# A change to a kernel

A Trainium2 kernel in raw Bass. Each change is traced through the code before it is run; then its result is given, and at the end why.

## The inputs

From the reference program:

~~~python
kernel_name = 'mk_vit_tower_cls_d2_tok_img768_r4_fc6875'
~~~

The reference program's inputs, by name, type and shape:

~~~text
x: float32 [8, 1, 256, 256]
cls_tok: float32 [1, 1, 192]
L0_tok_w: float32 [192, 1024]
L0_tok_b: float32 [192]
L0_attn_Wq: float32 [192, 192]
L0_attn_Wk: float32 [192, 192]
L0_attn_Wv: float32 [192, 192]
L0_attn_Wo: float32 [192, 192]
L0_ffn_w_fc: float32 [192, 6144]
L0_ffn_w_proj: float32 [6144, 192]
L0_ffn_w_gate: float32 [192, 8]
L1_attn_w_qkv: float32 [576, 192]
L1_attn_b_qkv: float32 [576]
L1_attn_w_proj: float32 [192, 192]
L1_attn_b_proj: float32 [192]
L1_ffn_router_w: float32 [16, 192]
L1_ffn_w1: float32 [192, 3072]
L1_ffn_w2: float32 [3072, 192]
~~~

## The kernel

This version passes the check below. Parts that the changes do not touch are left out, as marked.

~~~python
from contextlib import ExitStack
import concourse.bass as bass
from concourse import mybir
F32 = mybir.dt.float32
BF16 = mybir.dt.bfloat16
F32R = mybir.dt.float32r
I32 = mybir.dt.int32
ALU = mybir.AluOpType
ACT = mybir.ActivationFunctionType
X = mybir.AxisListType.X
XY = mybir.AxisListType.XY
B, D, PATCH = 8, 192, 64
S = PATCH + 1
KC, DC = 2, 96
DM = 2 * (D - 128)
NT = 5
HALF = 4 * S
NH, HD, HC = 12, 16, 6
TOKK = 8
EPS = 1e-5
HT = 128
MAGIC = 12582912.0
QMAX, SMIN = 255.0, 1e-8
# ... lines 24 to 29 left out
TWICE = 2 * 12
SLOT = 32
def build(nc, t):
    with ExitStack() as ctx:
        def sb(name, shape, dt=F32):
            return ctx.enter_context(nc.sbuf_tensor(name, shape, dt))
        def sem(name):
            return ctx.enter_context(nc.semaphore(name))
        PB = [ctx.enter_context(nc.psum_tensor(f"bank{i}", [128, 512], F32)) for i in range(8)]
        class Area:
            def __init__(self, name, words):
                self.raw, self.at, self.words = sb(name, [128, words]), 0, words
            def take(self, p, shape):
                n = 1
                for d in shape:
                    n *= d
                assert self.at + n <= self.words
                flat = self.raw[0:p, self.at:self.at + n]
                self.at += n
                names = "abcd"[:len(shape)]
                return flat.rearrange(f"p ({' '.join(names)}) -> p {' '.join(names)}", **dict(zip(names[1:], shape[1:])))
# ... lines 51 to 54 left out
        patches, w_tok = embed_in[:, :, 0:B * PATCH], embed_in[:, :, B * PATCH:]
        tok_bias = sb("tok_bias", [128, D])
        score_area = Area("score_area", ROWS * S)
        attn1_area = Area("attn1_area", 3 * KC * B * S + B * D + 2 * B * S + 8 * D)
        hidden_area = Area("hidden_area", ROWS * S)
        w_l0 = score_area.take(DC, [4, KC, D])
        w_gate0 = sb("w_gate0", [128, KC, E0])
        w_gate1 = sb("w_gate1", [128, KC, E1])
        ident = sb("ident", [128, 128])
# ... lines 64 to 67 left out
        xn = sb("xn", [128, NT, 128 + DM])
        xt = sb("xt", [128, KC, B * S])
        bn6 = sb("bn6", [128, NT, 6])
        mv = sb("mv", [128, NT, 2])
        var_eps = sb("var_eps", [128, NT])
        std = sb("std", [128, NT])
        rstd = sb("rstd", [128, NT])
        newton = sb("newton", [128, NT])
        shift = sb("shift", [128, NT])
# ... lines 77 to 84 stand in the diff
        rsum = sb("rsum", [128, NT])
        rinv = sb("rinv", [128, NT])
        left = sb("left", [128, NT, E1])
        comb0 = sb("comb0", [128, NT, E0])
        comb1 = sb("comb1", [128, NT, E1])
        raw_area = Area("raw_area", 2 * (KC * T0 * HT + T0 * D))
        fc_raw = raw_area.take(128, [2, KC, T0 * HT])
        pj_raw = raw_area.take(128, [2, T0, D])
# ... lines 93 to 110 left out
        row_pick = sb("row_pick", [128, E0 + E1])
        zeros = sb("zeros", [128, HALF], BF16)
        comb_dram = [nc.dram_tensor(f"comb{y}_dram", (n, B * S), F32).ap() for y, n in enumerate((E0, E1))]
        fold = sb("fold", [128, DM // 2])
        wq_raw = attn1_area.take(DC, [8, D])
        wq_amax = sb("wq_amax", [DC, 8])
        wq_scale = sb("wq_scale", [DC, 8])
        wq_inv = sb("wq_inv", [DC, 8])
        wq_int = score_area.take(DC, [8, D])
        w_qkv_t = sb("w_qkv_t", [DC, KC, 6 * DC], F32R)
        w_proj_t = sb("w_proj_t", [DC, KC, D], BF16)
        b_qkv = sb("b_qkv", [DC, 6])
        b_proj = sb("b_proj", [128, D])
        proj_scale = sb("proj_scale", [128, D])
# ... lines 125 to 168 left out
        def col(name, n=1):
# ... lines 170 to 172 left out
            at, w = columns[name]
            return c[:, at:at + w]
        def colp(name, p, i=0):
            at, _ = columns[name]
            return c[0:p, at + i:at + i + 1]
# ... lines 178 to 181 left out
        for name in ("exp_t", "exp_r", "exp_g", "exp_f", "s2", "s2_inv", "s2_z", "s2_lo", "s2_hi", "ratio"):
            col(name, 3)
        tok_in = [sem(f"tok_in{k}") for k in range(TOKK)]
# ... lines 185 to 190 stand in the diff
        raw_in = [sem(f"raw_in{s}") for s in range(2)]
        w_hi_done = [sem(f"w_hi_done{s}") for s in range(2)]
        w_lo_done = [sem(f"w_lo_done{s}") for s in range(2)]
        dve_done = sem("dve_done")
        act_done = sem("act_done")
        tok_mm = sem("tok_mm")
        ident_ready = sem("ident_ready")
        mv_ready = sem("mv_ready")
# ... lines 199 to 206 left out
        xt_dve = sem("xt_dve")
        pair_mm = sem("pair_mm")
# ... lines 209 to 221 stand in the diff
        gate_turn = sem("gate_turn")
        soft_in = sem("soft_in")
# ... lines 224 to 242 left out
        h_done = sem("h_done")
        wint_ready = sem("wint_ready")
        wint_t_mm = sem("wint_t_mm")
        wint_t_ready = sem("wint_t_ready")
# ... lines 247 to 300 left out
        def cls_cols(cols):
            return pairs(cols)[:, :, 0:2 * S:2 * S - 1]
        def patch_at(b):
            return 1 if b % 2 == 0 else 0
        def half(fm, kc, n):
            return fm[:, kc, 4 * n:4 * n + 4, :]
# ... lines 307 to 314 left out
        def rows(i):
            return 128 if i < 4 else B
        CHUNKS = [(0, 14), (14, 26), (26, 38), (38, 50)]
        TURN_BANKS = [(1, 2), (3, 0), (1, 2), (3, 0)]
# ... lines 319 to 321 left out
        SUMS = [2, 3, 4, 5]
# ... lines 323 to 330 left out
        LOAD_TILES = [T0] * E0 + [4] * 6
        LOADS = len(LOAD_TILES)
# ... lines 333 to 341 left out
        def entries_of(y, x):
            order = ENTRIES[y]
            at = order.index(("h", x))
            return order[at - 1:at + 1] if TILES[y][x].first and TILES[y][x].made else order[at:at + 1]
        def first_tile(y, turn):
            return next(x for x, tile in enumerate(TILES[y]) if tile.turn == turn)
# ... lines 348 to 350 left out
        def tiles_to(y, load):
            return sum(LOAD_TILES[E0 * y:load + 1])
        K_HEADS_ACT = (4, 5)
        block = ctx.enter_context(nc.Block())
        @block.sync
# ... lines 356 to 362 stand in the diff
            for s in range(2):
                load(s, t["fc0"][s], t["pj0"][s], T0)
            def comb_to_dram(y):
                sp.wait_ge(comb_t_ready, 2 * (y + 1))
                sp.dma_start(comb_dram[y], comb_t[0:(E0, E1)[y], :]).then_inc(comb_out, 16)
                sp.wait_ge(comb_out, 16 * (y + 1))
            def token_weights(y, turn):
                if turn >= 4:
                    sp.wait_ge(weighted[y], 2 * first_tile(y, turn - 3))
                row = TILES[y][first_tile(y, turn)].expert
                sp.dma_start(tok_w[turn % 4], comb_dram[y][row].partition_broadcast(128)).then_inc(tok_w_in[turn % 4], 16)
            def load0(n):
                sp.wait_ge(w_lo_done[n % 2], 4 * (n // 2))
                load(n % 2, t["fc0"][n], t["pj0"][n], T0)
            def load1(n):
                sp.wait_ge(w_lo_done[n % 2], 4 * ((E0 + n) // 2))
                if n == 1:
                    sp.wait_ge(pv_cls_mm, 1)
                    sp.wait_ge(e_ready, len(CHUNKS))
# ... lines 382 to 397 left out
            for b in range(B):
                lo = (b % 2) * PATCH
                if b % 4 == 0:
                    sp.wait_ge(h_done, 4 + b // 4)
                sp.dma_start(t["out"][b, 1:S, :], h[lo:lo + PATCH, b // 2, :]).then_inc(out_done, 16)
            sp.wait_ge(h_done, 6)
            sp.dma_start(t["out"][:, 0, :], h[0:B, 4, :]).then_inc(out_done, 16)
# ... lines 405 to 426 stand in the diff
                ones = v_pairs[64 * parity:64 * parity + 64, :, parity::2, :, HD:HD + 1]
                pool.memset(ones, 1.0).then_inc(v1_ones, 1)
            pool.wait_ge(sum_act, 2)
            pool.wait_ge(sum_dve, 2)
            pool.wait_ge(v1_ones, 2)
# ... lines 432 to 438 stand in the diff
                        pool.tensor_tensor(v_last[:, i, q::2, b, 0:HD], v_raw[:, 2 * i + b], own[:, q::2].broadcast_to([LR, HC, HD]),
                                           ALU.mult).then_inc(v_last_ready, 1)
                pool.tensor_scalar(v_last[:, i, :, :, HD], own.broadcast_to([LR, NH, 2]), 1.0, 0.0, ALU.mult,
# ... lines 442 to 444 left out
            pool.tensor_scalar(sc[:, a:z, :], sc[:, a:z, :], col("alpha"), MAGIC, ALU.mult, ALU.add).then_inc(last_t_ready, 1)
            for n, (a, z) in enumerate(CHUNKS[:-1]):
# ... lines 447 to 450 left out
        def _(pe):
            def wait_xt(r):
                pe.wait_ge(xt_act, 4 * (r + 1))
                pe.wait_ge(xt_dve, 2 * (r + 1))
            def transpose_x(r):
                for i in range(NT):
# ... lines 457 to 459 left out
                    for j in range(KC):
                        at = (i % 2) * 256 + j * 128 if i < 4 else j * B
# ... lines 462 to 465 left out
            def fill(n, bank=7):
                for _ in range(n):
                    pe.matmul(PB[bank][:, 0:HALF], zeros[:, 0:128], zeros[:], start=True, stop=True, skip_group_check=True)
# ... lines 469 to 471 left out
            def mm_kc(out, lhs, rhs):
                for kc in range(KC):
                    last = pe.matmul(out, lhs(kc), rhs(kc), start=(kc == 0), stop=(kc == KC - 1))
                return last
            def gate(r, w, n):
                wait_xt(r)
                pe.wait_ge(gates_in, 48)
                for m in range(2):
                    mm_kc(PB[3 + m][0:n, 0:HALF], lambda kc: w[0:(128, DM // 2)[kc], kc, 0:n],
                          lambda kc: xt[0:(128, DM // 2)[kc], kc, m * HALF:(m + 1) * HALF]).then_inc(gate_mm, 1)
# ... lines 482 to 487 left out
            def split3(out, lhs, rhs, start, stop):
                for n, (a, b) in enumerate(((0, 0), (0, 1), (1, 0))):
                    mm = pe.matmul(out, lhs[a], rhs[b], start=start and n == 0, stop=stop and n == 2,
                                   skip_group_check=True)
                return mm
            def comb_turn(layer, n_exp):
                pe.wait_ge(comb_ready, layer + 1)
                for i in range(NT):
                    n = rows(i)
                    out = PB[2][0:n_exp, i * 128:(i + 1) * 128] if i < 4 else PB[3][0:n_exp, 0:B]
                    last = pe.transpose(out, (comb0, comb1)[layer][0:n, i, :], ident[0:n, 0:n])
                last.then_inc(comb_mm, 1)
# ... lines 500 to 509 stand in the diff
                tiles = TILES[y]
                def entry(kind, x):
                    k = ENTRIES[y].index((kind, x))
                    if kind == "h" and tiles[x].j == 0:
                        pe.wait_ge(w_lo_done[tiles[x].slot], 4 * (tiles[x].load // 2) + 2)
                    for n in range(2):
                        if k >= 2:
                            pe.wait_ge(entry_out[y], 2 * k - 3 + n)
                        out, tok = PB[PAIRS[k % 2][n]][:, 0:HALF], slice(n * HALF, (n + 1) * HALF)
                        if kind == "w":
                            e = tiles[first_tile(y, x)].expert + (0, E0)[y]
                            mm = pe.matmul(out, row_pick[:, e:e + 1].broadcast_to([128, 128]), comb_t[:, tok],
                                           start=True, stop=True)
                        else:
# ... lines 524 to 526 left out
                            pe.matmul(out, fc_hi[:, s, 1, cols], x_mix[:, tok], start=False, stop=False,
                                      skip_group_check=True)
                            mm = pe.matmul(out, fc_lo[:, s, 1, cols], x_mix[:, tok], start=False,
                                           stop=True, skip_group_check=True)
                        mm.then_inc(entry_mm[y], 1)
                def project(x):
# ... lines 533 to 535 left out
                    for n in range(2):
# ... lines 537 to 540 left out
                        for part, hidden in enumerate((hid_hi, hid_lo)):
                            mm = pe.matmul(PB[SUMS[2 + n]][:, 0:HALF], pj_tails[:, s, j],
                                           hidden[:, x % 3, tok], start=x == 0 and part == 0, stop=part == 1,
                                           skip_group_check=True)
# ... lines 545 to 555 left out
            def turn_back(layer):
                for i in range(NT):
# ... lines 558 to 560 left out
                    out, at = PB[(0, 1, 6)[i // 2]][0:rows(i)], (i % 2) * D
                    pe.transpose(out[:, at:at + 128], tile_tokens(xt, 0, i), ident[:])
                    last = pe.matmul(out[:, at + 128:at + D], tile_tokens(xt, 1, i), fold[:], start=True, stop=True)
                    if i % 2 or i == 4:
                        last.then_inc(back_mm, 1)
            def statistics(r, stat, n, p):
                pe.wait_ge(stat_ready, r + 1)
                pe.transpose(PB[6][0:n, 0:p], stat, ident[0:p, 0:p]).then_inc(stat_t, 1)
# ... lines 569 to 590 stand in the diff
            for j in range(KC):
                for n in range(2):
                    mm_kc(PB[2 * j + n][0:DC, 0:HALF], lambda kc: w_qk[:, kc, j * DC:(j + 1) * DC],
# ... lines 594 to 633 stand in the diff
            for j in range(6):
                for n in range(2):
# ... lines 636 to 641 stand in the diff
                                           x[0:DC, kc, n * HALF:(n + 1) * HALF], start=kc + part == 0, stop=kc + part == 2)
                    mm.then_inc(qkv_mm, 1)
            statistics(0, stat_q[:].rearrange("p a j -> p (a j)"), 12, DC)
            def turn_v():
                own = [ident_bf[0:DC, 0:DC].rearrange("p (h q d) -> p h q d", q=2, d=HD)[:, :, q] for q in range(2)]
                pe.wait_ge(v_int_ready, 1)
                pe.wait_ge(ident_ready, 1)
                for n in range(2):
                    for what in range(3):
                        bank = PB[2 * what + n]
                        for b in range(4 * n, 4 * n + 4):
                            for kc in range(KC):
                                v = qkv_int[:, 4 + kc, b, :]
                                if what == 0:
                                    at = (b % 4) * D + kc * DC
                                    last = pe.transpose(bank[:, :].bitcast(BF16)[0:S, at:at + DC], v, ident_bf[0:DC, 0:DC])
                                elif what == 1:
                                    at = ((b % 4) * KC + kc) * (DC // 2)
                                    pe.matmul(bank[0:64, at:at + DC // 2], v[:, 1:S], own[0], start=True, stop=True)
                                    last = pe.matmul(bank[64:128, at:at + DC // 2], v[:, 0:S - 1], own[1], start=True, stop=True)
                                else:
                                    at = ((b % 4) * KC + kc) * (DC // 2)
# ... lines 664 to 669 left out
            for b in range(B):
                lo = SLOT * (b % 4)
# ... lines 672 to 676 left out
            for i in range(4):
                for kc in range(KC):
# ... lines 679 to 681 left out
                    bank = PB[2 + g % 6]
                    for b in (2 * i, 2 * i + 1):
                        lo = (b % 2) * PATCH
# ... lines 685 to 690 left out
            def turn_rows(c):
# ... lines 692 to 702 left out
                for g, bank in enumerate(TURN_BANKS[c]):
                    for k in ((0, 1, 2, 3), (4, 5))[g]:
                        at = (k % 4) * 128
# ... lines 706 to 723 left out
            def times_v_cls():
                for b in range(B):
                    for kc in range(KC):
                        at = (2 * b + kc) * TWICE
# ... lines 728 to 745 left out
            for i in range(4):
                for kc in range(KC):
                    at = (i % 2) * 256 + kc * 128
# ... lines 749 to 760 left out
            fill(46, 1)
            pe.wait_ge(mv_ready, 4)
            fill(14, 1)
            transpose_x(3)
            fill(4)
            gate(3, w_gate1, E1)
            wait_split_x(3)
            ffn(1, E1)
# ... lines 769 to 784 stand in the diff
                                   bias=shift[:, i:i + 1]).then_inc(xn_act, 1)
                    if r % 2:
                        act.activation(xn[:, i, D:], h[:, i, 128:D], ACT.Identity, scale=rstd[:, i:i + 1],
                                       bias=shift[:, i:i + 1]).then_inc(xn_act, 1)
                act.wait_ge(xt_mm, NT * r + 2)
                p = chunk_rows(r)
                for j in range(KC):
                    src = PB[0][0:p, :].rearrange("p (i j q) -> p i j q", i=2, j=2)[:, :, j]
                    act.activation(xt_patches(r, j, 0), src, ACT.Copy).then_inc(xt_act, 1)
                act.wait_ge(xt_mm, NT * r + 5)
                for j in range(KC):
                    to = (xt[:, j, 512:520].rearrange("p (i b) -> p i b", b=2) if r % 2
                          else cls_cols(xt[0:DC, j, :]))
                    act.activation(to, PB[2][0:p, j * B:(j + 1) * B].rearrange("p (i b) -> p i b", b=2),
                                   ACT.Copy).then_inc(xt_act, 1)
                if r:
                    act.wait_ge(xt_act, 4 * (r + 1))
                    act.wait_ge(xt_dve, 2 * (r + 1))
                    act.activation(xt_hi[0:p, 0, :], xt[0:p, 0, :], ACT.Copy).then_inc(xhi_ready, 1)
                    if r % 2:
                        k = DM // 2
                        act.activation(xt_hi[k:DM, 1, :], xt[k:DM, 1, :], ACT.Copy).then_inc(xhi_ready, 1)
                        act.activation(x_mix[0:k, :], xt[0:k, 1, :], ACT.Copy).then_inc(xhi_ready, 1)
                    else:
                        act.activation(xt_hi[0:p, 1, :], xt[0:p, 1, :], ACT.Copy).then_inc(xhi_ready, 1)
# ... lines 810 to 825 stand in the diff
                if piece < 2:
                    ins = act.activation(fc_hi[:, s, piece, 0:w * HT], fc_raw[:, s, piece, 0:w * HT], ACT.Copy)
                else:
                    ins = act.activation(pj_parts[:, s, 0:w, 0:D], pj_raw[:, s, 0:w, :], ACT.Copy)
                ins.then_inc(w_hi_done[s], 1)
            def ffn(y):
                tiles = TILES[y]
                def entry(kind, x):
                    k = ENTRIES[y].index((kind, x))
                    for n in range(2):
                        act.wait_ge(entry_mm[y], 2 * k + n + 1)
                        src, tok = PB[PAIRS[k % 2][n]][:, 0:HALF], slice(n * HALF, (n + 1) * HALF)
# ... lines 838 to 841 left out
                def hi_part(x):
                    for n in range(2):
                        act.wait_ge(weighted[y], 2 * x + n + 1)
                        tok = slice(n * HALF, (n + 1) * HALF)
# ... lines 846 to 852 stand in the diff
                entry("h", 0)
                comb_turned(y, (E0, E1)[y])
# ... lines 855 to 862 left out
            def comb_turned(layer, n_exp):
# ... lines 864 to 866 left out
                act.activation(comb_t[0:n_exp, 0:512], PB[2][0:n_exp, :], ACT.Copy).then_inc(comb_t_ready, 1)
                act.activation(comb_t[0:n_exp, 512:520], PB[3][0:n_exp, 0:B], ACT.Copy).then_inc(comb_t_ready, 1)
            def sums_out(layer):
                act.wait_ge(pj_mm[layer], len(TILES[layer]))
                for c in range(KC):
                    act.activation(xt[:, c, 0:HALF], PB[SUMS[2 * c]][:, 0:HALF], ACT.Copy).then_inc(sum_act, 1)
# ... lines 873 to 900 stand in the diff
                    g = 2 * j + n
                    act.wait_ge(qkv_mm, g + 1)
                    act.activation(half(qkv, j, n), PB[g % 8][0:DC, 0:HALF].rearrange("p (b s) -> p b s", s=S),
                                   ACT.Identity, scale=wq_scale[:, j:j + 1], bias=b_qkv[:, j:j + 1]).then_inc(qkv_ready, 1)
            v = qkv[:, 4:6]
            act.wait_ge(s1_ready, 1)
            act.activation(v, v, ACT.Copy, scale=colp("s1_inv", DC)).then_inc(v_act, 1)
            act.wait_ge(v_act, 1)
            act.activation(v, v, ACT.Copy, bias=MAGIC).then_inc(v_act, 1)
            act.wait_ge(v_dve, 1)
            act.wait_ge(s2_ready, 1)
            act.activation(v, v, ACT.Copy, scale=colp("ratio", DC, 2)).then_inc(v_act, 1)
# ... lines 913 to 957 left out
            def turned_rows(c, g):
                act.wait_ge(et_mm, 2 + 2 * c + g)
                bank, at = PB[TURN_BANKS[c][g]], HC * c + 4 * g
# ... lines 961 to 990 left out
            for g in range(2):
                act.wait_ge(o1t_mm, g + 1)
                src = PB[1 + g][:, :].bitcast(BF16)[0:DC, 0:512].rearrange("p (i j q) -> p i j q", i=2, j=2)
                for kc in range(KC):
                    last = act.activation(o1_t[:, kc, 256 * g:256 * (g + 1)].rearrange("p (i q) -> p i q", i=2),
                                          src[:, :, kc], ACT.Copy)
                    if kc == 0:
                        last.then_inc(act_done, 1)
                act.wait_ge(act_done, 3 + g)
# ... lines 1000 to 1005 left out
        def _(dve):
            steps = [0]
            def then(ins):
                steps[0] += 1
                ins.then_inc(dve_done, 1)
                dve.wait_ge(dve_done, steps[0])
            def settle(ins):
                steps[0] += 1
# ... lines 1014 to 1027 stand in the diff
                then(dve.reciprocal(rstd[:], std[:]))
                then(dve.scalar_tensor_tensor(newton[:], rstd[:], -0.5, rstd[:], ALU.mult, ALU.mult))
                then(dve.tensor_tensor(newton[:], newton[:], var_eps[:], ALU.mult))
                dve.scalar_tensor_tensor(rstd[:], newton[:], 1.5, rstd[:], ALU.add, ALU.mult).then_inc(rstd_ready, 1)
                dve.wait_ge(rstd_ready, r + 1)
                dve.scalar_tensor_tensor(shift[:], mv[:, :, 0], -1.0, rstd[:], ALU.mult, ALU.mult).then_inc(shift_ready, 1)
                for i in (0, 2, 4):
                    n = rows(i)
                    dve.tensor_scalar(xn[0:n, i, 0:D], h[0:n, i, :], mv[0:n, i, 0:1], rstd[0:n, i:i + 1],
                                      ALU.subtract, ALU.mult).then_inc(xn_dve, 1)
                    if r % 2:
                        dve.tensor_scalar(xn[0:n, i, D:], h[0:n, i, 128:D], mv[0:n, i, 0:1], rstd[0:n, i:i + 1],
                                          ALU.subtract, ALU.mult).then_inc(xn_dve, 1)
                dve.wait_ge(xt_mm, NT * r + 4)
                for j in range(KC):
                    src = PB[1][0:chunk_rows(r), :].rearrange("p (i j q) -> p i j q", i=2, j=2)[:, :, j]
                    dve.tensor_copy(xt_patches(r, j, 2), src).then_inc(xt_dve, 1)
# ... lines 1045 to 1077 left out
            def weights_lo(load, piece):
                s, w = load % 2, LOAD_TILES[load]
                dve.wait_ge(w_hi_done[s], 3 * (load // 2) + piece + 1)
                if piece < 2:
                    lo, raw, hi = (fc[:, s, piece, 0:w * HT] for fc in (fc_lo, fc_raw, fc_hi))
                    dve.tensor_tensor(lo, raw, hi.bitcast(F32), ALU.subtract).then_inc(w_lo_done[s], 1)
                else:
                    for part, cols in ((pj_head, slice(0, 128)), (pj_tail, slice(128, D))):
                        dve.tensor_tensor(part[1][:, s, 0:w], pj_raw[:, s, 0:w, cols], part[0][:, s, 0:w].bitcast(F32),
                                          ALU.subtract).then_inc(w_lo_done[s], 1)
            def ffn(y, n_exp):
                tiles = TILES[y]
                for x in range(len(tiles)):
# ... lines 1091 to 1095 left out
                    for n in range(2):
                        tok = slice(n * HALF, (n + 1) * HALF)
# ... lines 1098 to 1100 left out
                    for n in range(2):
                        tok = slice(n * HALF, (n + 1) * HALF)
                        dve.wait_ge(hid_hi_ready[y], 2 * x + n + 1)
# ... lines 1104 to 1113 stand in the diff
                    dve.tensor_copy(xt[:, c, HALF:2 * HALF], PB[SUMS[2 * c + 1]][:, 0:HALF]).then_inc(sum_dve, 1)
                for g in range(3):
                    dve.wait_ge(back_mm, 3 * layer + g + 1)
                    n, w = (128, 2) if g < 2 else (B, 1)
                    hh = h[0:n, 2 * g:2 * g + w, :]
                    dve.tensor_tensor(hh, hh, PB[(0, 1, 6)[g]][0:n, 0:w * D].rearrange("p (i d) -> p i d", d=D),
                                      ALU.add).then_inc(h_done, 1)
                    if layer == 0:
                        dve.wait_ge(h_done, g + 1)
                        for i in range(2 * g, 2 * g + w):
                            token_stats(2, i)
            def statistics(r, n, p):
                dve.wait_ge(stat_t, r + 1)
                dve.tensor_reduce(red[0:n, r:r + 1], PB[6][0:n, 0:p], X, ALU.max).then_inc(red_ready, 1)
# ... lines 1128 to 1154 left out
            settle(dve.memset(col("magic"), MAGIC))
            settle(dve.memset(col("magic_top"), MAGIC + QMAX))
# ... lines 1157 to 1160 left out
            for i, k in enumerate((-LN2, EXP_B / EXP_A, EXP_C / EXP_A)):
                settle(dve.memset(exp_k[:, i:i + 1], k))
            settle(dve.memset(stat_o[:], -3.0e38))
# ... lines 1164 to 1205 stand in the diff
                hh = h[0:n, 2 * g:2 * g + w, :]
                then(dve.scalar_tensor_tensor(hh, PB[(6, 7, 0)[g]][0:n, 0:w * D].rearrange("p (i d) -> p i d", d=D), 0.1, hh,
                                              ALU.mult, ALU.add))
                for i in range(2 * g, 2 * g + w):
                    token_stats(1, i)
# ... lines 1211 to 1217 stand in the diff
            for j in range(6):
                dve.wait_ge(qkv_ready, 2 * j + 2)
                settle(dve.tensor_reduce(stat_q[:, 0, j:j + 1], qkv[:, j], XY, ALU.max))
# ... lines 1221 to 1223 left out
            dve.wait_ge(dve_done, steps[0])
# ... lines 1225 to 1271 left out
            for kc in range(KC):
                q = cls_cols(qkv_int[:, kc].rearrange("p b s -> p (b s)")).unsqueeze(3).broadcast_to([DC, 4, 2, SLOT])
                own = cls_mask[:, kc, :].unsqueeze(1).unsqueeze(1).broadcast_to([DC, 4, 2, SLOT])
# ... lines 1275 to 1402 left out
            def output(i):
# ... lines 1404 to 1406 left out
                for b in range(2):
                    lo = PATCH * b
# ... lines 1409 to 1534 left out
~~~

## The check

Each version is built for the chip and then run in the instruction-level simulator with its race detector on. The run must end, and the outputs must be finite and agree with the reference within bounds. A version can fail by a data race, a semaphore race, a deadlock, NaN or inf, wrong values, a read of memory that it has not written, or a refusal by the build. The simulator fills memory that was never written with NaN and refuses most reads of bytes that still belong to an earlier tile.

## Change 1, to the kernel above

~~~diff
--- before.py
+++ after.py
@@ -77,8 +77,9 @@
         eps_c = sb("eps_c", [128, 1])
         z0 = attn1_area.take(DC, [KC, B, S])
         w_qk, w_vo = (attn1_area.take(DC, [KC, D]) for _ in range(2))
-        u0 = attn1_area.take(S, [B, D])
-        a0_cls = attn1_area.take(S, [B, B])
+        x_rows = attn1_area.take(S, [B, D])
+        o0 = attn1_area.take(DC, [KC, B, S])
+        o0_cls = attn1_area.take(DC, [KC, B])
         s0, a0 = (attn1_area.take(S, [B, S]) for _ in range(2))
         logits, below, probs = (sb(name, [128, NT, E1 + 8]) for name in ("logits", "below", "probs"))
         first_root = sb("first_root", [128, 1])
@@ -185,6 +186,7 @@
         bias_in = sem("bias_in")
         w_l0_in = sem("w_l0_in")
         consts_in = sem("consts_in")
+        ident_in = sem("ident_in")
         gates_in = sem("gates_in")
         wq_in = sem("wq_in")
         bq_in = sem("bq_in")
@@ -209,13 +211,14 @@
         z0_mm = sem("z0_mm")
         pair_ready = sem("pair_ready")
         z0_ready = sem("z0_ready")
-        a0_cls_zero = sem("a0_cls_zero")
-        u0_mm = sem("u0_mm")
-        u0_ready = sem("u0_ready")
+        x_rows_mm = sem("x_rows_mm")
+        x_rows_ready = sem("x_rows_ready")
         s0_mm = sem("s0_mm")
         s0_ready = sem("s0_ready")
         a0_ready = sem("a0_ready")
-        a0_cls_ready = sem("a0_cls_ready")
+        o0_mm = sem("o0_mm")
+        o0_act = sem("o0_act")
+        o0_dve = sem("o0_dve")
         y0_mm = sem("y0_mm")
         gate_mm = sem("gate_mm")
         gate_out = sem("gate_out")
@@ -356,7 +359,10 @@
         def _(sp):
             for k in range(TOKK):
                 sp.dma_start(embed_in[:, k, :], t["embed_in"][k]).then_inc(tok_in[k], 16)
+            sp.dma_start(tok_bias[:], t["tok_bias"].partition_broadcast(128)).then_inc(bias_in, 16)
+            sp.dma_start(h[0:B, 4, :], t["cls_tok"].partition_broadcast(B)).then_inc(bias_in, 16)
             sp.dma_start(w_l0[:], t["w_l0"]).then_inc(w_l0_in, 16)
+            sp.dma_start(ident[:], t["ident"]).then_inc(ident_in, 16)
             def load(s, fc, pj, w):
                 sp.dma_start(fc_raw[:, s, :, 0:w * HT], fc).then_inc(raw_in[s], 16)
                 sp.dma_start(pj_raw[:, s, 0:w, :], pj).then_inc(raw_in[s], 16)
@@ -405,22 +411,20 @@
             sp.wait_ge(out_done, 16 * (B + 1))
         @block.gpsimd
         def _(pool):
-            pool.dma_start(tok_bias[:], t["tok_bias"].partition_broadcast(128)).then_inc(bias_in, 16)
-            pool.dma_start(h[0:B, 4, :], t["cls_tok"].partition_broadcast(B)).then_inc(bias_in, 16)
-            pool.dma_start(ident[:], t["ident"]).then_inc(consts_in, 16)
+            pool.wait_ge(tok_in[TOKK - 1], 16)
+            pool.dma_start(row_pick[:], t["row_pick"]).then_inc(gates_in, 16)
+            pool.dma_start(w_gate0[:], t["w_gate0"]).then_inc(gates_in, 16)
+            pool.dma_start(w_gate1[:], t["w_gate1"]).then_inc(gates_in, 16)
+            pool.dma_start(wq_raw[:, 0:6, :], t["w_qkv"]).then_inc(wq_in, 16)
+            pool.dma_start(wq_raw[:, 6:8, :], t["w_proj"]).then_inc(wq_in, 16)
+            pool.dma_start(fold[:], t["fold"]).then_inc(consts_in, 16)
             pool.dma_start(head_mask[:], t["head_mask"]).then_inc(consts_in, 16)
             pool.dma_start(cls_mask[:], t["cls_mask"]).then_inc(consts_in, 16)
             pool.dma_start(last_mask[:], t["last_mask"]).then_inc(consts_in, 16)
-            pool.dma_start(fold[:], t["fold"]).then_inc(consts_in, 16)
-            pool.wait_ge(tok_in[TOKK - 1], 16)
-            pool.dma_start(wq_raw[:, 0:6, :], t["w_qkv"]).then_inc(wq_in, 16)
-            pool.dma_start(wq_raw[:, 6:8, :], t["w_proj"]).then_inc(wq_in, 16)
-            pool.dma_start(row_pick[:], t["row_pick"]).then_inc(gates_in, 16)
-            pool.dma_start(w_gate0[:], t["w_gate0"]).then_inc(gates_in, 16)
-            pool.dma_start(w_gate1[:], t["w_gate1"]).then_inc(gates_in, 16)
             pool.dma_start(b_qkv[:], t["b_qkv"]).then_inc(bq_in, 16)
             pool.dma_start(b_proj[:], t["b_proj"].partition_broadcast(128)).then_inc(bq_in, 16)
             pool.wait_ge(tok_mm, 4)
+            pool.wait_ge(xt_dve, 2)
             pool.memset(v_pairs[:], 0.0).then_inc(v_zero, 1)
             pool.wait_ge(v_zero, 1)
             for parity in range(2):
@@ -432,7 +436,7 @@
             pool.memset(e_last.bitcast(F32), 0.0).then_inc(e_last_zero, 1)
             pool.wait_ge(v_raw_ready, 2)
             own = last_mask[:].unsqueeze(2)
-            pool.wait_ge(consts_in, 80)
+            pool.wait_ge(consts_in, 64)
             for i in range(4):
                 for b in range(2):
                     for q in range(2):
@@ -500,10 +504,10 @@
             def turn_weights(hr):
                 for kc in range(KC):
                     for j in range(4):
-                        last = pe.transpose(PB[2 + 2 * hr + kc][0:DC, j * DC:(j + 1) * DC],
+                        last = pe.transpose(PB[3 + 2 * hr + kc][0:DC, j * DC:(j + 1) * DC],
                                             wq_int[:, 4 * hr + j, kc * DC:(kc + 1) * DC], ident[0:DC, 0:DC])
                     if hr:
-                        last = pe.matmul(PB[4 + kc][:, 4 * DC:5 * DC], wq_scale[:, 6 + kc:7 + kc].broadcast_to([DC, 128]),
+                        last = pe.matmul(PB[5 + kc][:, 4 * DC:5 * DC], wq_scale[:, 6 + kc:7 + kc].broadcast_to([DC, 128]),
                                          ident[0:DC, 0:DC], start=True, stop=True)
                     last.then_inc(wint_t_mm, 1)
             def ffn(y, n_exp):
@@ -569,22 +573,27 @@
                 pe.wait_ge(red_ready, r + 1)
                 pe.matmul(PB[7][:, 0:n], red[0:n, r:r + 1].broadcast_to([n, 128]), ident[0:n, 0:n],
                           start=True, stop=True).then_inc(stat_b, 1)
-            for k in range(TOKK):
+            def embed(k, i):
+                return pe.matmul(PB[i][:, 0:D], patches[:, k, i * 128:(i + 1) * 128], w_tok[:, k, :],
+                                 start=(k == 0), stop=(k == TOKK - 1), skip_group_check=True)
+            for k in range(TOKK - 2):
                 pe.wait_ge(tok_in[k], 16)
                 for i in range(4):
-                    mm = pe.matmul(PB[i][:, 0:D], patches[:, k, i * 128:(i + 1) * 128], w_tok[:, k, :],
-                                   start=(k == 0), stop=(k == TOKK - 1))
-                    if k == TOKK - 1:
-                        mm.then_inc(tok_mm, 1)
+                    embed(k, i)
+            pe.wait_ge(tok_in[TOKK - 2], 16)
+            pe.wait_ge(tok_in[TOKK - 1], 16)
+            for i in range(4):
+                embed(TOKK - 2, i)
+                embed(TOKK - 1, i).then_inc(tok_mm, 1)
             pe.wait_ge(zeros_ready, 1)
-            fill(12)
+            fill(4)
             pe.wait_ge(w_l0_in, 16)
             for n, (first, second) in enumerate(((0, 1), (2, 3))):
                 for j in range(KC):
                     mm_kc(PB[4 + n][0:DC, j * D:(j + 1) * D], lambda kc: w_l0[:, first, kc, j * DC:(j + 1) * DC],
                           lambda kc: w_l0[:, second, kc, :]).then_inc(pair_mm, 1)
-            fill(10)
-            pe.wait_ge(consts_in, 80)
+            fill(8)
+            pe.wait_ge(ident_in, 16)
             transpose_x(0)
             wait_xt(0)
             pe.wait_ge(pair_ready, 1)
@@ -594,40 +603,49 @@
                           lambda kc: xt_half(kc, n)).then_inc(z0_mm, 1)
             pe.wait_ge(pair_ready, 2)
             for b in range(B):
-                last = mm_kc(PB[4 + b // 2][0:S, (b % 2) * D:(b % 2 + 1) * D], lambda kc: xt[0:DC, kc, b * S:(b + 1) * S],
-                             lambda kc: w_vo[:, kc, :])
+                for kc in range(KC):
+                    at = (b % 2) * D + kc * DC
+                    last = pe.transpose(PB[4 + b // 2][0:S, at:at + DC], xt[0:DC, kc, b * S:(b + 1) * S],
+                                        ident[0:DC, 0:DC])
                 if b % 2:
-                    last.then_inc(u0_mm, 1)
+                    last.then_inc(x_rows_mm, 1)
             pe.wait_ge(z0_ready, 4)
             for b in range(B):
                 last = mm_kc(PB[b // 4][0:S, (b % 4) * S:(b % 4 + 1) * S], lambda kc: z0[:, kc, b, :],
                              lambda kc: xt[0:DC, kc, b * S:(b + 1) * S])
                 if b % 4 == 3:
                     last.then_inc(s0_mm, 1)
-            pe.wait_ge(wint_ready, 1)
-            turn_weights(0)
-            pe.wait_ge(u0_ready, 4)
-            for b in range(B):
-                pe.wait_ge(a0_ready, b // 4 + 1)
-                i, lo = b // 2, (b % 2) * PATCH
-                last = pe.matmul(PB[6 + i // 2][lo:lo + PATCH, (i % 2) * D:(i % 2 + 1) * D],
-                                 a0[:, b, patch_at(b):patch_at(b) + PATCH], u0[:, b, :], start=True, stop=True)
-                if b % 4 == 3:
+            for n in range(2):
+                pe.wait_ge(x_rows_ready, (2, 4)[n])
+                pe.wait_ge(a0_ready, n + 1)
+                for j in range(KC):
+                    bank = PB[(2, 4)[n] + j]
+                    for b in range(4 * n, 4 * n + 4):
+                        last = pe.matmul(bank[0:DC, (b % 4) * S:(b % 4 + 1) * S], x_rows[:, b, j * DC:(j + 1) * DC],
+                                         a0[:, b, :], start=True, stop=True)
+                    last.then_inc(o0_mm, 1)
+            o0_cols = o0.rearrange("p j b s -> p j (b s)")
+            for i in range(NT):
+                pe.wait_ge(o0_act, (1, 1, 2, 2, 4)[i])
+                pe.wait_ge(o0_dve, min(i // 2 + 1, 2))
+                lhs = o0_cols[:, :, 2 * S * i + 1:2 * S * i + 129] if i < 4 else o0_cls
+                last = mm_kc(PB[(6, 7, 0)[i // 2]][0:rows(i), (i % 2) * D:(i % 2 + 1) * D],
+                             lambda kc: lhs[:, kc, :], lambda kc: w_vo[:, kc, :])
+                if i % 2 or i == 4:
                     last.then_inc(y0_mm, 1)
-            pe.wait_ge(a0_cls_ready, 2)
-            for b in range(B):
-                last = pe.matmul(PB[0][0:B, 0:D], a0_cls[:, b, :], u0[:, b, :], start=b == 0, stop=b == B - 1)
-            last.then_inc(y0_mm, 1)
-            turn_weights(1)
-            fill(20, 1)
-            pe.wait_ge(wint_t_ready, 6)
+            fill(34, 1)
             transpose_x(1)
             fill(4)
             gate(1, w_gate0, E0)
             wait_split_x(1)
             ffn(0, E0)
+            pe.wait_ge(consts_in, 64)
             turn_back(0)
-            fill(34)
+            pe.wait_ge(wint_ready, 1)
+            turn_weights(0)
+            pe.wait_ge(h_done, 3)
+            turn_weights(1)
+            fill(10)
             transpose_x(2)
             fill(16)
             wait_split_x(2)
@@ -636,6 +654,10 @@
                     g = 2 * j + n
                     if g >= 8:
                         pe.wait_ge(qkv_ready, g - 7)
+                    if g == 0:
+                        pe.wait_ge(wint_t_ready, 2)
+                    if g == 5:
+                        pe.wait_ge(wint_t_ready, 6)
                     for kc in range(KC):
                         for part, x in enumerate((xt_hi, xt_lo)):
                             mm = pe.matmul(PB[g % 8][0:DC, 0:HALF], w_qkv_t[:, kc, j * DC:(j + 1) * DC],
@@ -769,16 +791,17 @@
             turn_back(1)
         @block.scalar
         def _(act):
+            def pair_out(n, pair):
+                act.wait_ge(pair_mm, 2 * n + 2)
+                act.activation(pair[:], PB[4 + n][0:DC, 0:KC * D].rearrange("p (j d) -> p j d", d=D),
+                               ACT.Copy).then_inc(pair_ready, 1)
             def layernorm(r):
                 if r == 0:
                     act.wait_ge(eps_ready, 1)
                 act.wait_ge(mv_ready, r + 1)
                 act.activation(std[:], mv[:, :, 1], ACT.Sqrt, bias=eps_c[:]).then_inc(std_ready, 1)
                 if r == 0:
-                    for n, pair in enumerate((w_qk, w_vo)):
-                        act.wait_ge(pair_mm, 2 * n + 2)
-                        act.activation(pair[:], PB[4 + n][0:DC, 0:KC * D].rearrange("p (j d) -> p j d", d=D),
-                                       ACT.Copy).then_inc(pair_ready, 1)
+                    pair_out(0, w_qk)
                 act.wait_ge(shift_ready, r + 1)
                 for i in (1, 3):
                     act.activation(xn[:, i, 0:D], h[:, i, :], ACT.Identity, scale=rstd[:, i:i + 1],
@@ -810,16 +833,16 @@
             def softmax_exp(r, n):
                 act.wait_ge(soft_in, r + 1)
                 act.activation(probs[:, :, 0:n + 8], below[:, :, 0:n + 8], ACT.Exp).then_inc(soft_exp, 1)
-            def turned_weights():
+            def turned_weights(hr):
                 for kc in range(KC):
-                    act.wait_ge(wint_t_mm, kc + 1)
-                    act.activation(w_qkv_t[:, kc, 0:4 * DC], PB[2 + kc][0:DC, 0:4 * DC], ACT.Copy).then_inc(wint_t_ready, 1)
-                for kc in range(KC):
-                    act.wait_ge(wint_t_mm, kc + 3)
-                    act.activation(w_qkv_t[:, kc, 4 * DC:6 * DC], PB[4 + kc][0:DC, 0:2 * DC], ACT.Copy).then_inc(act_done, 1)
-                    act.activation(w_proj_t[:, kc, :], PB[4 + kc][0:DC, 2 * DC:4 * DC], ACT.Copy).then_inc(wint_t_ready, 1)
-                    act.activation(proj_scale[:, kc * DC:(kc + 1) * DC], PB[4 + kc][:, 4 * DC:5 * DC],
-                                   ACT.Copy).then_inc(wint_t_ready, 1)
+                    act.wait_ge(wint_t_mm, 2 * hr + kc + 1)
+                    if hr == 0:
+                        act.activation(w_qkv_t[:, kc, 0:4 * DC], PB[3 + kc][0:DC, 0:4 * DC], ACT.Copy).then_inc(wint_t_ready, 1)
+                    else:
+                        act.activation(w_qkv_t[:, kc, 4 * DC:6 * DC], PB[5 + kc][0:DC, 0:2 * DC], ACT.Copy).then_inc(act_done, 1)
+                        act.activation(w_proj_t[:, kc, :], PB[5 + kc][0:DC, 2 * DC:4 * DC], ACT.Copy).then_inc(wint_t_ready, 1)
+                        act.activation(proj_scale[:, kc * DC:(kc + 1) * DC], PB[5 + kc][:, 4 * DC:5 * DC],
+                                       ACT.Copy).then_inc(wint_t_ready, 1)
             def weights_hi(load, piece):
                 s, w = load % 2, LOAD_TILES[load]
                 act.wait_ge(raw_in[s], 32 * (load // 2 + 1))
@@ -846,7 +869,7 @@
                         act.activation(hid_hi[:, x % 3, tok], hid_w[:, x % 2, tok], ACT.Copy).then_inc(hid_hi_ready[y], 1)
                 def next_weights(x):
                     j, load = tiles[x].j, tiles[x].load
-                    if load and j <= 2 and load + 1 < LOADS:
+                    if j <= 2 and load + 1 < LOADS:
                         if j == 2 and load > E0 * y:
                             act.wait_ge(pj_mm[y], tiles_to(y, load - 1))
                         weights_hi(load + 1, j)
@@ -873,28 +896,35 @@
             act.wait_ge(eps_ready, 1)
             act.activation(first_root[:], eps_c[:], ACT.Sqrt)
             layernorm(0)
+            pair_out(1, w_vo)
             for j in range(KC):
                 for n in range(2):
                     act.wait_ge(z0_mm, 2 * j + n + 1)
                     act.activation(half(z0, j, n), PB[2 * j + n][0:DC, 0:HALF].rearrange("p (b s) -> p b s", s=S),
                                    ACT.Copy).then_inc(z0_ready, 1)
-            for first in range(2):
-                for piece in range(3):
-                    weights_hi(first, piece)
-            for g in range(4):
-                act.wait_ge(u0_mm, g + 1)
-                act.activation(u0[:, 2 * g:2 * g + 2, :], PB[4 + g][0:S, 0:2 * D].rearrange("p (b d) -> p b d", d=D),
-                               ACT.Copy).then_inc(u0_ready, 1)
+                    if 2 * j + n in (0, 1):
+                        weights_hi(0, n)
             for n in range(2):
                 act.wait_ge(s0_mm, n + 1)
                 act.activation(s0[:, 4 * n:4 * n + 4, :], PB[n][0:S, 0:HALF].rearrange("p (b s) -> p b s", s=S),
                                ACT.Copy, scale=0.001).then_inc(s0_ready, 1)
-            turned_weights()
+            for n in range(2):
+                act.wait_ge(o0_mm, 2 * n + 1)
+                act.activation(half(o0, 0, n), PB[(2, 4)[n]][0:DC, 0:HALF].rearrange("p (b s) -> p b s", s=S),
+                               ACT.Copy).then_inc(o0_act, 1)
+            act.wait_ge(o0_act, 2)
+            act.wait_ge(o0_dve, 2)
+            for j in range(KC):
+                act.activation(o0_cls[:, j, :].rearrange("p (i b) -> p i b", b=2),
+                               cls_cols(o0[:, j].rearrange("p b s -> p (b s)")), ACT.Copy).then_inc(o0_act, 1)
+            weights_hi(0, 2)
             layernorm(1)
             softmax_exp(0, E0)
             ffn(0)
             sums_out(0)
+            turned_weights(0)
             layernorm(2)
+            turned_weights(1)
             act.wait_ge(bq_in, 32)
             for j in range(6):
                 for n in range(2):
@@ -1014,14 +1044,15 @@
                 ins.then_inc(dve_done, 1)
             def token_stats(r, i):
                 settle(dve.bn_stats(bn6[0:rows(i), i, :], h[0:rows(i), i, :]))
-            def layernorm(r):
+            def spread(i):
+                settle(dve.bn_aggr(mv[0:rows(i), i, :], bn6[0:rows(i), i, :]))
+            def layernorm(r, left_over=range(NT)):
                 dve.wait_ge(dve_done, steps[0])
-                for i in range(NT):
-                    last = dve.bn_aggr(mv[0:rows(i), i, :], bn6[0:rows(i), i, :])
-                    if i < NT - 1:
-                        settle(last)
+                for i in left_over[:-1]:
+                    spread(i)
+                i = left_over[-1]
                 dve.wait_ge(dve_done, steps[0])
-                last.then_inc(mv_ready, 1)
+                dve.bn_aggr(mv[0:rows(i), i, :], bn6[0:rows(i), i, :]).then_inc(mv_ready, 1)
                 dve.wait_ge(mv_ready, r + 1)
                 then(dve.tensor_scalar(var_eps[:], mv[:, :, 1], EPS, None, ALU.add))
                 dve.wait_ge(std_ready, r + 1)
@@ -1104,10 +1135,30 @@
                         dve.tensor_tensor(hid_lo[:, x % 3, tok], hid_w[:, x % 2, tok], hid_hi[:, x % 3, tok].bitcast(F32),
                                           ALU.subtract).then_inc(hid_lo_ready[y], 1)
                     j, load = tiles[x].j, tiles[x].load
-                    if load and j <= 2 and load + 1 < LOADS:
+                    if j <= 2 and load + 1 < LOADS:
                         if j == 2 and load > E0 * y:
                             dve.wait_ge(pj_mm[y], tiles_to(y, load - 1))
                         weights_lo(load + 1, j)
+                    if y == 0 and j >= 3 and load <= 2:
+                        whole_weights(3 * load + j - 3)
+            def whole_weights(piece):
+                if piece == 0:
+                    dve.wait_ge(wq_in, 32)
+                dve.wait_ge(dve_done, steps[0])
+                part = slice(4 * (piece % 2), 4 * (piece % 2) + 4)
+                if piece < 2:
+                    settle(dve.tensor_reduce(wq_amax[:, part], wq_raw[:, part], X, ALU.max, apply_absolute_value=True))
+                elif piece == 2:
+                    settle(dve.tensor_scalar(wq_scale[:], wq_amax[:], 1.0 / 127.0, SMIN, ALU.mult, ALU.max))
+                elif piece == 3:
+                    settle(dve.reciprocal(wq_inv[:], wq_scale[:]))
+                elif piece < 6:
+                    settle(dve.tensor_tensor(wq_int[:, part], wq_raw[:, part],
+                                             wq_inv[:, part].unsqueeze(2).broadcast_to([DC, 4, D]), ALU.mult))
+                elif piece == 6:
+                    settle(dve.tensor_scalar(wq_int[:], wq_int[:], MAGIC, MAGIC, ALU.add, ALU.subtract))
+                elif piece == 7:
+                    dve.tensor_scalar(wq_int[:], wq_int[:], -128.0, 127.0, ALU.max, ALU.min).then_inc(wint_ready, 1)
             def add_sums(layer):
                 dve.wait_ge(pj_mm[layer], len(TILES[layer]))
                 for c in range(KC):
@@ -1164,42 +1215,31 @@
             settle(dve.memset(stat_y[:], -3.0e38))
             dve.memset(eps_c[:], EPS).then_inc(eps_ready, 1)
             dve.wait_ge(bias_in, 32)
+            token_stats(0, 4)
             for i in range(4):
                 dve.wait_ge(tok_mm, i + 1)
                 settle(dve.tensor_tensor(h[:, i, :], PB[i][:, 0:D], tok_bias[:], ALU.add))
-                if i:
-                    dve.wait_ge(dve_done, steps[0] - 1)
-                    token_stats(0, i - 1)
-            token_stats(0, 4)
-            dve.wait_ge(dve_done, steps[0])
-            token_stats(0, 3)
-            layernorm(0)
-            dve.wait_ge(consts_in, 80)
+                dve.wait_ge(dve_done, steps[0] - 1)
+                spread(i - 1 if i else 4)
+                dve.wait_ge(dve_done, steps[0] - 1)
+                token_stats(0, i)
+            layernorm(0, (3,))
+            dve.wait_ge(ident_in, 16)
             dve.tensor_copy(ident_bf[:], ident[:]).then_inc(ident_ready, 1)
-            dve.wait_ge(dve_done, steps[0])
-            dve.wait_ge(wq_in, 32)
-            then(dve.tensor_reduce(wq_amax[:], wq_raw[:], X, ALU.max, apply_absolute_value=True))
-            then(dve.tensor_scalar(wq_scale[:], wq_amax[:], 1.0 / 127.0, SMIN, ALU.mult, ALU.max))
-            then(dve.reciprocal(wq_inv[:], wq_scale[:]))
-            then(dve.tensor_tensor(wq_int[:], wq_raw[:], wq_inv[:].unsqueeze(2).broadcast_to([DC, 8, D]), ALU.mult))
-            then(dve.tensor_scalar(wq_int[:], wq_int[:], MAGIC, MAGIC, ALU.add, ALU.subtract))
-            dve.tensor_scalar(wq_int[:], wq_int[:], -128.0, 127.0, ALU.max, ALU.min).then_inc(wint_ready, 1)
-            dve.memset(a0_cls[:], 0.0).then_inc(a0_cls_zero, 1)
             for piece in range(2):
                 weights_lo(0, piece)
+            for g in range(4):
+                dve.wait_ge(x_rows_mm, g + 1)
+                dve.tensor_copy(x_rows[:, 2 * g:2 * g + 2, :],
+                                PB[4 + g][0:S, 0:2 * D].rearrange("p (b d) -> p b d", d=D)).then_inc(x_rows_ready, 1)
             for n in range(2):
                 dve.wait_ge(s0_ready, n + 1)
                 s = s0[:, 4 * n:4 * n + 4, :]
                 dve.scalar_tensor_tensor(a0[:, 4 * n:4 * n + 4, :], s, 1.0, s, ALU.add, ALU.mult).then_inc(a0_ready, 1)
-            for piece in range(3):
-                weights_lo(1, piece)
-            dve.wait_ge(a0_cls_zero, 1)
             for n in range(2):
-                dve.wait_ge(a0_ready, n + 1)
-                own = a0_cls.rearrange("p b m -> p (b m)")[:, 4 * n * (B + 1):(4 * n + 3) * (B + 1) + 1:B + 1]
-                dve.tensor_copy(own.rearrange("p (i q) -> p i q", q=2),
-                                cls_cols(a0[:, 4 * n:4 * n + 4, :].rearrange("p b s -> p (b s)"))).then_inc(a0_cls_ready, 1)
-            weights_lo(0, 2)
+                dve.wait_ge(o0_mm, 2 * n + 2)
+                dve.tensor_copy(half(o0, 1, n), PB[(2, 4)[n] + 1][0:DC, 0:HALF].rearrange("p (b s) -> p b s", s=S)).then_inc(
+                    o0_dve, 1)
             for g in range(3):
                 dve.wait_ge(y0_mm, g + 1)
                 n, w = (128, 2) if g < 2 else (B, 1)
@@ -1211,7 +1251,9 @@
             layernorm(1)
             split_x(1, E0)
             route(0, E0, 2, comb0)
+            weights_lo(0, 2)
             ffn(0, E0)
+            dve.wait_ge(consts_in, 64)
             add_sums(0)
             layernorm(2)
             split_x(2)
~~~

### Trace

1. The hunks in order.
- Areas: `u0`, `a0_cls` out; `x_rows`, `o0`, `o0_cls` in.
- Semaphores: `ident_in`, `x_rows_*`, `o0_*` added, the old ones removed.
- SP: gains the `tok_bias`, `cls_tok` and `ident` loads.
- Pool: DMAs reordered, `consts_in` falls to 64, extra wait `xt_dve` 2.
- PE: `turn_weights` to banks 3 to 6, embed loop split, attention 0 rewritten through `o0`, `turn_weights` after `turn_back(0)`, new waits in the qkv loop.
- ACT: `pair_out`, `turned_weights(hr)`, weights of load 1 moved into `ffn`.
- DVE: `spread`, `whole_weights` in `ffn(0)`, x_rows and o0 copies, `weights_lo(0, 2)` later.

2. Space. `attn1_area` holds 3120+1536+1040+1536 = 7232 words. Printed takes: z0 1040, w_qk and w_vo 768, x_rows 1536, o0 1040, o0_cls 16, s0 and a0 1040, wq_raw 1536, in all 6976. They fit with 256 to spare. Whether left-out lines take more is not visible.

3. DMA counts. `bias_in` gets two increments on SP, 32. `ident_in` gets 16. `consts_in` now counts fold, head_mask, cls_mask, last_mask: 64, and the printed waits on Pool, PE and DVE ask 64. `gates_in` is 48, `wq_in` 32, `bq_in` 32. First reads: `ident` by `transpose_x(0)` and `ident_bf`, both after `ident_in` 16; `fold` by `turn_back(0)`, after `pe.wait_ge(consts_in, 64)`; `row_pick` after `gate`'s `gates_in` 48. No read precedes its load.

4. Embedding. k = 0 to 5 accumulate in banks 0 to 3; then for each i, k = 6 and 7, with start only at k = 0. Each bank has one group, so no start clears another's bits. `tok_mm` reaches 4. DVE reads bank i after `tok_mm` i+1 while PE works on bank i+1.

5. Does `spread` read unfinished statistics? Let token_stats(0,4) be step s. i=0: add is s+1, wait s, spread(4) is s+2, wait s+1, stats(0) is s+3. i=1: add s+4, wait s+3, spread(0), wait s+4, stats(1). After i=3, `layernorm(0, (3,))` waits for all, runs only bn_aggr of 3, and raises `mv_ready`. Every tile is aggregated once, after its statistics. Default `range(NT)` gives 0 to 3 and then 4, as before.

6. Pair products. Bank 4 is copied by `pair_out(0, ...)` inside layernorm 0, bank 5 by `pair_out(1, w_vo)` after it. PE waits `pair_ready` 1 before z0 and 2 before writing banks 4 to 7. ACT's layernorm 0 needs only `transpose_x(0)`, already issued ahead of that wait, so there is no cycle.

7. x_rows. Transposes take [96, 65] into rows 0:65 at columns 0, 96, 192, 288 of bank 4+b//2; DVE copies 384 columns per g. First trip g=0: bank 4, `x_rows_mm` 1; last g=3: bank 7, 4. Ahead of them DVE does `weights_lo(0, 0)` and `(0, 1)`, which need `weights_hi(0, n)`, issued by ACT in the z0 loop after z0_mm 1 and 2. PE raises those before waiting on z0_ready. This closes.

8. s0 and o0. s0 overwrites banks 0 and 1 after `z0_ready` 4. For n=0, o0 uses banks 2 and 3, drained by the same wait; for n=1 banks 4 and 5, drained by x_rows_ready, already 4. The increments run n0j0, n0j1, n1j0, n1j1 = 1 to 4; ACT waits 1 and 3 for j=0 in banks 2 and 4, DVE waits 2 and 4 for j=1 in banks 3 and 5. The reading engines never share a bank here.

9. Are the values the same? Before, out = a0ᵀ·(x·w_vo). Now o0[d, q] = Σ_t x[t, d]·a0[t, q], then o0ᵀ·w_vo: the same product by associativity. Slice for i: columns 130i+1 to 130i+128, so an even b gives its columns 1 to 64 and an odd b its 0 to 63, which matches `patch_at`. The cls columns are 0 and 129 of each pair, stored in order 2i+b. So the rows land where h expects.

10. Order of y0. i=0,1 wait act 1, dve 1; i=2,3 wait 2, 2; i=4 waits act 4, dve 2. ACT writes `o0_cls` only after `o0_act` 2 and `o0_dve` 2. Banks 6 and 7 were freed by x_rows_ready 4; bank 0 by a0_ready 2, which follows s0_ready 2. `y0_mm` rises at i=1, 3, 4, matching DVE's three waits. Groups in one bank follow each other, so a later start harms no finished sum. `fill(34, 1)` hits bank 1, also freed by a0_ready 2.

11. Weights of load 1. The guard `load and` is gone, so tiles j=0,1,2 of load 0 prepare load 1. At j=2, `load > E0 * y` is 0 > 0, so no wait, and slot 1 has no earlier user. `w_lo_done[1]` still gains 1+1+2; PE asks 2 for the first tile of load 1, met at x=1. `weights_lo(0, 2)` stands before `ffn(0, E0)`. One question stays: SP's `load0(3)` waits `w_lo_done[1]` 4, now reached only inside ffn(0). If it stood before a token weight that load 0's tiles need, a cycle would arise. The SP order (382 to 397) is left out; the "w" entries show that made turns get their weights from PE instead.

12. `whole_weights`. T0 and E0 are left out; pieces numbered 3*load + j - 3 need six tiles per load, and three loads, for exactly 0 to 8. Each waits for all earlier DVE steps: amax halves, scale, reciprocal, products, rounding, clamp. Piece 7 (load 2, j=4) raises `wint_ready`. `wq_int` sits at words 1536 to 3072 of `score_area`, after `w_l0`; no printed line writes there during ffn(0). Any left-out alias cannot be judged.

13. `turn_weights`. hr=0 uses banks 3 and 4, summed banks drained by `sums_out` and `add_sums`; turn_back reads the xt those write, though its waits (558 to 560) are left out. hr=1 uses banks 5 and 6; bank 6 was turn_back's, read by DVE before `h_done` 3, which PE waits for. ACT waits 1, 2 then 3, 4. `wint_t_ready` becomes 2 then 6. In qkv, g=0 waits 2, covering w_qkv_t columns for j ≤ 3 and banks 3 and 4; g=5 waits 6 before bank 5. For j=4, the columns 4*DC onward are copied on ACT before the copies that reach 6, on a queue the Trainium skill's PSUM page calls strict FIFO; the last kc=1 copy is two instructions ahead of the final increment.

14. Cycle around layernorm 2. PE's `turn_weights(1)` needs DVE's h_done only; ACT's layernorm 2 needs `transpose_x(2)`, which PE issues after it without waiting on ACT's `turned_weights(1)`. g=0's wait needs `turned_weights(0)`, before layernorm 2 on ACT. No cycle. `act_done` still reaches 2 before `3 + g`.

15. Weighing. No printed line gives a fault. The riskiest new access is `turn_weights(1)` writing bank 6 under the residual add, closed by `pe.wait_ge(h_done, 3)`. The remaining doubt is the left-out SP order and area aliases. The forecast is a pass.

Verdict before the run: it passes the check (chance of passing: 77 in 100).

### Result

The version passed the check. It also gave the right result on a Trainium2 chip.

## Why change 1 passed

A near version failed with a semaphore race:

~~~text
SemaphoreRace: Activation (I-2851) increments semaphore 145:o0_ready from 2 to 3 and is not ordered after PE (I-362)'s wait for it >= 2, which can be met by DVE (I-3828) (incremented it to 2) and also by this update: on hardware the wait may pass after either.
~~~

From that version to this one:

~~~diff
--- before.py
+++ after.py
@@ -218,5 +218,6 @@
         a0_ready = sem("a0_ready")
         o0_mm = sem("o0_mm")
-        o0_ready = sem("o0_ready")
+        o0_act = sem("o0_act")
+        o0_dve = sem("o0_dve")
         y0_mm = sem("y0_mm")
         gate_mm = sem("gate_mm")
@@ -626,5 +627,6 @@
             o0_cols = o0.rearrange("p j b s -> p j (b s)")
             for i in range(NT):
-                pe.wait_ge(o0_ready, (2, 2, 4, 4, 6)[i])
+                pe.wait_ge(o0_act, (1, 1, 2, 2, 4)[i])
+                pe.wait_ge(o0_dve, min(i // 2 + 1, 2))
                 lhs = o0_cols[:, :, 2 * S * i + 1:2 * S * i + 129] if i < 4 else o0_cls
                 last = mm_kc(PB[(6, 7, 0)[i // 2]][0:rows(i), (i % 2) * D:(i % 2 + 1) * D],
@@ -910,9 +912,10 @@
                 act.wait_ge(o0_mm, 2 * n + 1)
                 act.activation(half(o0, 0, n), PB[(2, 4)[n]][0:DC, 0:HALF].rearrange("p (b s) -> p b s", s=S),
-                               ACT.Copy).then_inc(o0_ready, 1)
-            act.wait_ge(o0_ready, 4)
+                               ACT.Copy).then_inc(o0_act, 1)
+            act.wait_ge(o0_act, 2)
+            act.wait_ge(o0_dve, 2)
             for j in range(KC):
                 act.activation(o0_cls[:, j, :].rearrange("p (i b) -> p i b", b=2),
-                               cls_cols(o0[:, j].rearrange("p b s -> p (b s)")), ACT.Copy).then_inc(o0_ready, 1)
+                               cls_cols(o0[:, j].rearrange("p b s -> p (b s)")), ACT.Copy).then_inc(o0_act, 1)
             weights_hi(0, 2)
             layernorm(1)
@@ -1237,5 +1240,5 @@
                 dve.wait_ge(o0_mm, 2 * n + 2)
                 dve.tensor_copy(half(o0, 1, n), PB[(2, 4)[n] + 1][0:DC, 0:HALF].rearrange("p (b s) -> p b s", s=S)).then_inc(
-                    o0_ready, 1)
+                    o0_dve, 1)
             for g in range(3):
                 dve.wait_ge(y0_mm, g + 1)
~~~

The easiest place to break was the hand-over of `o0` to the `w_vo` matmuls, because two engines fill it. ACT copies `half(o0, 0, n)` and DVE copies `half(o0, 1, n)`; tile 0 needs both for n=0.

The near version counted all four copies on one `o0_ready` and had PE wait for 2. PE has already issued every `o0_mm` matmul by then, so ACT's n=1 copy needs only `o0_mm` 3 and nothing orders it behind PE's wait. The count 2 could mean ACT n=0 plus DVE n=0, or two ACT copies with DVE's n=0 half still missing.

The message says this: the Activation increment from 2 to 3 is not ordered after PE's wait for 2, which DVE's increment can meet. The update is ACT's n=1 copy, since the `o0_cls` copies wait for 4; the wait is likely that of tile 0.

The split into `pe.wait_ge(o0_act, (1, 1, 2, 2, 4)[i])` and `pe.wait_ge(o0_dve, min(i // 2 + 1, 2))` gives each count one engine, so each value names one set of copies. The `o0_cls` copies also wait for `o0_act` 2 and `o0_dve` 2. The rule is the message's: a wait must not be reachable by different unordered increments.

The trace in hindsight. The forecast was right. Step 10 decided the key place: its values (act 1, 1, 2, 2, 4; dve 1, 1, 2, 2, 2) recount correctly, but it never asked whether another increment could meet those waits, and step 15 ranked bank 6 as the riskiest access instead.

Step 6 is false where it says layernorm 0 "needs only `transpose_x(0)`": it also waits for `pair_mm` 2 and for `eps_ready`, `mv_ready` and `shift_ready` 1. All of PE's share is issued earlier, so the absence of a cycle stands.

Steps 11 and 12 rested on left-out lines: the SP order, T0, E0 and TILES. The pass settles the feared SP cycle, the aliases and `wint_ready` being reached.

To carry over. When a change lets two engines fill one buffer for a third, check whether the waiter's count on a shared semaphore can be reached by a different mix of unordered increments. One semaphore per producing engine, as here, makes each count name its copies.
